# A change to a kernel

A Trainium2 kernel in raw Bass. Each change is traced through the code before it is run; then its result is given, and at the end why.

## The inputs

The reference program's inputs, by name, type and shape:

~~~text
x: float32 [100000, 64]
src: int32 [50000]
dst: int32 [50000]
edge_type_8: int32 [50000]
node_type_4: int32 [100000]
L0_gnn_k_lin: float32 [4, 64, 64]
L0_gnn_q_lin: float32 [4, 64, 64]
L0_gnn_v_lin: float32 [4, 64, 64]
L0_gnn_a_lin: float32 [4, 64, 64]
L0_gnn_rel_att: float32 [8, 64, 64]
L0_gnn_rel_msg: float32 [8, 64, 64]
L0_gnn_rel_pri: float32 [8]
L0_gnn_skip: float32 [4]
L1_gnn_proj_cosim: float32 [64, 64]
L1_gnn_W_ffn: float32 [64, 64]
L1_gnn_b_ffn: float32 [64]
L2_gnn_W0: float32 [64, 128]
L2_gnn_b0: float32 [128]
L2_gnn_W1: float32 [128, 64]
L2_gnn_b1: float32 [64]
L3_gnn_Wq: float32 [64, 64]
L3_gnn_bq: float32 [64]
L3_gnn_Wk: float32 [64, 64]
L3_gnn_bk: float32 [64]
L3_gnn_Wv: float32 [64, 64]
L3_gnn_bv: float32 [64]
L3_gnn_Wo: float32 [64, 64]
L3_gnn_bo: float32 [64]
L3_gnn_Wf: float32 [64, 64]
L3_gnn_bf: float32 [64]
L3_gnn_gamma: float32 [64]
L3_gnn_beta: float32 [64]
~~~

## The kernel

This version passes the check below. Parts that the changes do not touch are left out, as marked.

~~~python
from contextlib import ExitStack
import numpy as np
import concourse.bass as bass
from concourse import mybir
P = 128
D = 64
NODES = 100000
EDGES = 50000
GE = 512
TU = GE // P
U = 3
NG = -(-EDGES // (GE * U)) * U
EP = NG * GE
CH = EP // P
GN = 1024
RN = GN // P
NP = NG * GN
PADN = NODES
TW = 68
FAR = 8388608.0
BIG = 1.7e38
# ... lines 22 to 28 stand in the diff
BF16 = mybir.dt.bfloat16
ALU = mybir.AluOpType
ACT = mybir.ActivationFunctionType
AX = mybir.AxisListType.X
CONST_COLS = [("ident", 128), ("ones", 128), ("heads", 128), ("types", 4), ("rels", 4), ("less_rels", 4), ("eps", 1)]
WEIGHT_COLS = [
    ("q", 256), ("kv", 256), ("att", 256), ("msg", 256), ("pri", 4), ("a", 256), ("skip", 256),
    ("proj", 64), ("ffnT", 64), ("bffn", 1), ("bffn_row", 64),
    ("w0", 128), ("b0", 1), ("w1", 64), ("b1", 1), ("b1_row", 64),
    ("wq", 64), ("bq", 1), ("wk", 64), ("bk", 1), ("wv", 64), ("bv", 1),
# ... lines 39 to 49 left out
class Step:
# ... lines 51 to 54 left out
    def on(self):
        return not isinstance(self.n, int) or 0 <= self.n < NG
    def first(self):
        return isinstance(self.n, int) and self.n == 0
def run_groups(eng, body, u=U, tail=LAST):
    for n in range(NG + tail):
        body(Step(n, n // u, n % u, u))
def wait(eng, sem, value, passed=None):
    if isinstance(value, int) and value <= 0:
        return
    eng.wait_ge(sem, value)
    if passed is not None and not isinstance(value, int):
        eng.sem_inc(passed, 1)
class Chain:
    def __init__(self, eng, sem, step, per):
        self.eng, self.sem, self.base, self.per, self.i = eng, sem, step.n * per, per, 0
    def link(self, ins):
        self.i += 1
        assert self.i <= self.per
        ins.then_inc(self.sem, 1)
        self.eng.wait_ge(self.sem, self.base + self.i)
# ... lines 76 to 83 left out
class Norm:
# ... lines 85 to 120 left out
    def root(self, a, st, eps):
        a.wait_ge(self.summed, st.n + 1)
        a.activation(self.std[:, :], self.ss[:, :], ACT.Sqrt, bias=eps, scale=1.0 / D).then_inc(self.rooted, 1)
# ... lines 124 to 129 left out
class Small:
    def __init__(self, s, name, rows=RN):
# ... lines 132 to 145 left out
    def root(self, a, st, eps):
        a.wait_ge(self.summed, st.n + 1)
        wait(a, self.inverted, st.n)
        a.activation(self.std[:, :], self.ss[:, :], ACT.Sqrt, bias=eps, scale=1.0 / D).then_inc(self.rooted, 1)
# ... lines 150 to 152 left out
class Scope:
# ... lines 154 to 160 left out
    def sb(self, name, shape, dt=F32):
        return self.ctx.enter_context(self.nc.sbuf_tensor(f"{self.tag}_{name}", shape, dt))
    def ps(self, name, shape, dt=F32):
        return self.ctx.enter_context(self.nc.psum_tensor(f"{self.tag}_ps_{name}", shape, dt))
    def sem(self, name):
        self.used.append(self.nc.alloc_semaphore(f"{self.tag}_s_{name}"))
        return self.used[-1]
    def sems(self, name, n=U):
        return [self.sem(f"{name}{i}") for i in range(n)]
    def norm(self, name, rows):
        return Norm(self.sb, self.sem, f"{self.tag}_{name}", rows)
def edge_rows(table, at, width=D):
    return table[bass.ds(at, GE), :].rearrange("(u p) f -> p u f", p=P)
def node_rows(table, at):
    return table[bass.ds(at, GN), :].rearrange("(p j) f -> p j f", j=RN)
def over_parts(row, at, parts):
    return row[bass.ds(at, GE)].partition_broadcast(parts)
class Env:
    pass
def build(nc, x, node_type, src_idx, dst_idx, etype_row, dst_row, chunk_id, edge_id, consts, weights, out):
# ... lines 181 to 185 left out
    e.T0 = dram("t0", [NP, TW])
    e.XD = dram("xd", [EP, TW])
# ... lines 188 to 201 left out
    with ExitStack() as ctx:
        keep = Scope(nc, ctx, "keep")
        e.pe_passed, e.sp_passed, e.pool_passed = [keep.sem(f"{n}_passed") for n in ("pe", "sp", "pool")]
        e.cst = keep.sb("consts", [P, CONST_W])
        e.wts = keep.sb("weights", [P, WEIGHT_W])
        e.C = {n: e.cst[:, a:b] for n, (a, b) in CONST_AT.items()}
        e.W = {n: e.wts[:, a:b] for n, (a, b) in WEIGHT_AT.items()}
        e.relu_b = keep.sb("relu_b", [P, D])
        e.bq8 = keep.sb("bq8", [P, 1])
        e.bfo = keep.sb("bfo", [P, D])
        e.bfo_cent = keep.sb("bfo_cent", [P, D])
        e.bfo_beta = keep.sb("bfo_beta", [P, D])
# ... lines 214 to 219 stand in the diff
        e.scat_ptr = keep.sb("scat_ptr", [P, CH], I32)
        e.scat_out = keep.sb("scat_out", [P, CH], I32)
        e.ptr_pay = keep.sb("ptr_pay", [P, CH, 2])
        e.ptrs = keep.sb("ptrs", [P, CH, 2])
        e.has = keep.sb("has", [P, CH])
        e.gate = keep.sb("gate", [P, CH])
        e.idx1 = keep.sb("idx1", [P, CH], I32)
        e.idxsd = keep.sb("idxsd", [P, CH], I32)
        e.idx2 = keep.sb("idx2", [P, CH], I32)
        e.segc = keep.sb("segc", [P, CH])
        e.segn = keep.sb("segn", [P, CH])
        tables(nc, e, dst_row, chunk_id, edge_id, src_idx, dst_idx, node_type, consts, weights)
        dense(nc, e, NG)
        scores(nc, e)
        softmax(nc, e)
        attend(nc, e)
        difference(nc, e)
        propagate(nc, e)
# ... lines 238 to 244 stand in the diff
        dst = s.sb("dst", [P, CH], I32)
        prv = s.sb("prev", [P, CH], I32)
        nxt = s.sb("next", [P, CH], I32)
        eid = s.sb("eid", [P, CH])
        eid_major = s.sb("eid_major", [P, CH])
# ... lines 250 to 252 left out
        ends = s.sb("ends", [P, P])
        carry = s.sb("carry", [P, 1])
        sig = s.sb("sig", [P, 256])
        row_sum = s.sb("row_sum", [P, 1])
        b1_cent, left, wide, total = [s.sb(n, [P, D]) for n in ("b1_cent", "left", "wide", "total")]
# ... lines 258 to 266 stand in the diff
        loaded, chain, turned, carried, stored, back = [s.sem(n) for n in
# ... lines 268 to 275 stand in the diff
                pool.dma_start(e.gather0[:, :, 0:TU], src_idx).then_inc(idx_in, 16)
                pool.dma_start(e.gather0[:, :, TU:2 * TU], dst_idx).then_inc(idx_in, 16)
                pool.dma_start(eid_major[:, :], edge_id).then_inc(idx_in, 16)
                wait(pool, meta_done, 1, e.pool_passed)
                rows_of = lambda t: t.rearrange("(p j) -> p j", j=CH)
# ... lines 281 to 283 left out
                wait(pool, stored, 48, e.pool_passed)
# ... lines 285 to 289 left out
            def _(sp):
                chunks = lambda off: dst_row[off:off + EP].rearrange("(p j) -> p j", j=CH)
                sp.dma_start(e.wts[:, :], weights).then_inc(weights_in, 16)
                sp.dma_start(dst[:, :], chunks(1)).then_inc(loaded, 16)
                sp.dma_start(prv[:, :], chunks(0)).then_inc(loaded, 16)
# ... lines 295 to 322 stand in the diff
                    ins.then_inc(chain, 1)
                    v.wait_ge(chain, n[0])
                v.wait_ge(loaded, 80)
                link(v.tensor_tensor(e.segc[:, :], dst[:, :], prv[:, :], ALU.is_equal))
                link(v.tensor_tensor(e.segn[:, :], dst[:, :], nxt[:, :], ALU.is_equal))
# ... lines 328 to 342 left out
                for half in range(2):
                    link(v.tensor_copy(e.a_pair[half * D:(half + 1) * D, :, :], a_types[:, :, half, :]))
                    link(v.tensor_copy(e.msg_twice[:, :, half, :], e.W["msg"].rearrange("p (c m) -> p c m", c=4)))
# ... lines 346 to 353 left out
                link(v.tensor_tensor(e.bfo_beta[:, :], e.bfo[:, :], e.W["beta"], ALU.add))
                for to, w in ((e.W["wfx"][:, 0:D], e.W["wfx"][:, 0:D]), (e.W["wob"][:, 0:D], e.W["wob"][:, 0:D]),
                              (e.W["wf2"][:, 0:D], e.W["wf2"][:, 0:D]), (e.W["wf2"][:, P:P + D], e.W["wf2"][:, P:P + D]),
                              (e.bfo_cent[:, :], e.bfo[:, :])):
                    link(v.tensor_reduce(row_sum[:, :], w, AX, ALU.add))
                    link(v.tensor_scalar(row_sum[:, :], row_sum[:, :], 1.0 / D, None, ALU.mult))
                    link(v.tensor_scalar(to, w, row_sum[:, 0:1], None, ALU.subtract))
                link(v.tensor_copy(e.w1_pair[:, 0, :], e.W["w1"]))
                link(v.tensor_reduce(row_sum[:, :], e.W["w1"], AX, ALU.add))
                link(v.tensor_scalar(row_sum[:, :], row_sum[:, :], 1.0 / D, None, ALU.mult))
                link(v.tensor_scalar(e.w1_pair[:, 1, :], e.W["w1"], row_sum[:, 0:1], None, ALU.subtract))
                link(v.tensor_reduce(row_sum[:, :], e.W["b1_row"], AX, ALU.add))
# ... lines 366 to 373 stand in the diff
                        link(v.tensor_copy(piece[:, :], left[:, :]))
                        link(v.tensor_copy(wide[:, :], piece[:, :]))
                        link(v.tensor_tensor(left[:, :], left[:, :], wide[:, :], ALU.subtract))
                        link(v.scalar_tensor_tensor(out=total[:, :], in0=wide[:, :], scalar=e.C["ident"][:, third:third + 1],
# ... lines 378 to 392 stand in the diff
                v.tensor_copy(e.ptr_pay[:, :, 0], eid_major[:, :])
                v.tensor_copy(e.ptr_pay[:, :, 1], ps_major[2][:, :])
                link(v.tensor_copy(dstf[:, :, :], e.gather0[:, :, TU:2 * TU]))
                v.scalar_tensor_tensor(out=by_group(e.scat_out[:, :]), in0=by_group(ps_major[0][:, :]), scalar=FAR,
                                       in1=dstf[:, :, :], op0=ALU.mult, op1=ALU.add)
                link(v.tensor_scalar(by_group(tmp[:, :]), dstf[:, :, :], TW / 2.0, TW / 2.0 - 1.0, ALU.mult, ALU.add))
# ... lines 399 to 413 left out
class Dense:
    PARTS = 4
    ON_V = 4
    def __init__(self, s, e, first, count):
        self.s, self.e, self.first, self.count = s, e, first, count
        slots = lambda name, n=U: [s.sb(f"d{name}_{i}", [P, RN, D]) for i in range(n)]
        one = lambda name: s.sb(f"d{name}", [P, RN, D])
        self.xin, self.x2, self.c2, self.h2, self.x3, self.h3, self.x4 = [
# ... lines 422 to 427 left out
        self.ps_hid = [s.ps(f"dhid{half}", [P, GE]) for half in range(2)]
        self.ps_m, self.ps_h = s.ps("dm", [P, RN, 2, D]), s.ps("dh", [P, RN, 2, D])
        self.n2, self.n3, self.n4 = Small(s, "dn2"), Small(s, "dn3"), Small(s, "dn4")
        self.x_in, self.h2_out, self.h3_out, self.x4_out = [s.sems(n) for n in ("dxi", "dh2o", "dh3o", "dx4o")]
# ... lines 432 to 437 left out
        self.rows = lambda b: b.unsqueeze(1).broadcast_to([P, RN, D])
    def on(self, b):
        return 0 <= b.n < self.count
    def at(self, b):
        return (self.first + b.n) * GN
    def steps(self):
        return self.count + 4
    def sync(self, sp, st):
        if self.on(st):
            wait(sp, self.x2_done, st.n - (U - 1), self.e.sp_passed)
            sp.dma_start(self.xin[st.s][:, :, :], node_rows(self.e.x, self.at(st))).then_inc(self.x_in[st.s], 16)
        b = st.back(2)
        if self.on(b):
            wait(sp, self.h2_done, b.n + 1, self.e.sp_passed)
            sp.dma_start(node_rows(self.e.U2, self.at(b) + EP), self.h2[b.s][:, :, :]).then_inc(self.h2_out[b.s], 16)
        b = st.back(4)
        if self.on(b):
            wait(sp, self.h3_done, b.n + 1, self.e.sp_passed)
            wait(sp, self.h3_rows, b.n + 1, self.e.sp_passed)
            sp.dma_start(node_rows(self.e.U3, self.at(b) + EP), self.h3[b.s][:, :, :]).then_inc(self.h3_out[b.s], 16)
        b = st.back(6)
        if self.on(b):
            wait(sp, self.x4_done, b.n + 1, self.e.sp_passed)
            sp.dma_start(node_rows(self.e.out, self.at(b)), self.x4[b.s][:, :, :]).then_inc(self.x4_out[b.s], 16)
    def sync_end(self, sp):
        for sems in (self.h2_out, self.h3_out, self.x4_out):
            for i in range(U):
                wait(sp, sems[i], 16 * len(range(i, self.count, U)), self.e.sp_passed)
    def vector(self, v, st, part):
        e, d, f, f1, g = self.e, st, st.back(2), st.back(3), st.back(4)
        n2, n3, n4 = self.n2, self.n3, self.n4
        if part == 0:
            if self.on(f1):
                n3.recip(v, f1)
            if self.on(d):
                v.wait_ge(self.x_in[d.s], 16 * (d.k + 1))
                wait(v, self.x3_done, d.n - (U - 1))
                v.tensor_tensor(self.x2[d.s][:, :, :], self.xin[d.s][:, :, :], self.rows(e.relu_b[:, :]), ALU.add).then_inc(self.x2_done, 1)
            if self.on(f1):
                k = RN - self.ON_V
                v.wait_ge(n3.inverted, f1.n + 1)
                wait(v, self.h3_out[f1.s], 16 * f1.k)
                v.scalar_tensor_tensor(out=self.h3[f1.s][:, k:RN, :], in0=self.c3[f1.n % 2][:, k:RN, :], scalar=0.0,
                                       in1=n3.rstd[:, k:RN].unsqueeze(2).broadcast_to([P, RN - k, D]),
# ... lines 482 to 526 left out
    def scalar(self, a, st, part):
# ... lines 528 to 535 left out
        if part == 0:
# ... lines 537 to 540 left out
            if self.on(f1):
                scale_rows(self.n3, self.c3[f1.n % 2], self.h3, f1, self.h3_out, self.h3_done, RN - self.ON_V)
# ... lines 543 to 552 left out
        if part == 2:
# ... lines 554 to 556 left out
            if self.on(d1):
                for half in range(2):
                    a.wait_ge(self.hid_ready, 2 * d1.n + half + 1)
                    a.activation(self.hid[:, half, :], self.ps_hid[half][:, :], ACT.Relu, bias=e.W["b0"]).then_inc(self.hid_kept, 1)
            if self.on(d):
                self.n2.root(a, d, eps)
        if part == 3:
            if self.on(d):
                scale_rows(self.n2, self.c2[d.s], self.h2, d, self.h2_out, self.h2_done, RN)
            if self.on(f):
                self.n3.root(a, f, eps)
    def tensor(self, pe, st, part):
# ... lines 569 to 575 left out
        if part == 0:
            if self.on(m2):
# ... lines 578 to 580 left out
                for j in range(RN):
                    a, c = j % 2, j // 2
                    if j % 4 == 0:
                        pe.matmul(self.ps_m[:, j:j + 4, :, :], e.ones3[:, :], e.bias_m[:, :, :, :], start=True, stop=False,
# ... lines 585 to 598 left out
        if part == 2:
            if self.on(d):
                wait(pe, self.t2_kept, d.n + 1, passed)
                for half in range(2):
                    wait(pe, self.hid_kept, 2 * (d.n - 1) + half + 1, passed)
                    pe.matmul(self.ps_hid[half][:, :], e.W["w0"][64 * half:64 * half + 64, :],
                              self.h2t[64 * half:64 * half + 64, :], start=True, stop=True).then_inc(self.hid_ready, 1)
            if self.on(f):
# ... lines 607 to 609 left out
                for bank in range(2):
                    pe.matmul(self.ps_h[:, 4 * bank:4 * bank + 4, :, :], e.ones3[:, :], e.bias_h[:, :, :, :],
# ... lines 612 to 618 left out
def dense(nc, e, count):
    with ExitStack() as ctx:
        s = Scope(nc, ctx, "den")
        den = Dense(s, e, 0, count)
        ptr_out = s.sem("ptr_out")
        XU = 6
# ... lines 625 to 631 stand in the diff
        with nc.Block() as block:
# ... lines 633 to 638 stand in the diff
                                            oob_is_err=False).then_inc(ptr_out, 16)
                wait(pool, ptr_out, 16 * CH, e.pool_passed)
                for k, b in enumerate(early):
                    i = k % XU
                    wait(pool, xd_out[i], 16 * (k // XU), e.pool_passed)
                    for u in range(TU):
                        pool.indirect_dma_start(xd[i][:, u, :], None, e.T0,
                                                bass.IndirectOffsetOnAxis(ap=e.gather0[:, b, TU + u:TU + u + 1], axis=0),
                                                bounds_check=NP - 1, oob_is_err=False).then_inc(gathered[i], 16)
            @block.sync
# ... lines 649 to 654 stand in the diff
                        sp.dma_start(edge_rows(e.XD, early[k] * GE, TW), xd[i][:, :, :]).then_inc(xd_out[i], 16)
                den.sync_end(sp)
                for i in range(XU):
                    wait(sp, xd_out[i], 16 * len(range(i, len(early), XU)), e.sp_passed)
            @block.vector
# ... lines 660 to 673 left out
def scores(nc, e):
    with ExitStack() as ctx:
# ... lines 676 to 678 left out
        xg = [s.sb(f"xg{i}", [P, R, TW]) for i in range(U)]
# ... lines 680 to 683 left out
        et = [s.sb(f"et{i}", [P, GE], I32) for i in range(U)]
# ... lines 685 to 693 left out
        gathered, et_in, h_out, xd_in, v_out = [s.sems(n) for n in ("g", "et", "ho", "xd", "vo")]
        dst_in, xd_out = s.sems("di"), s.sems("xdo")
# ... lines 696 to 702 left out
        with nc.Block() as block:
            @block.gpsimd
            def _(pool):
                def body(st):
                    b = st
                    i = b.s
                    wait(pool, h_done, b.n - (U - 1), e.pool_passed)
                    wait(pool, ptr_c, b.n - (U - 1), e.pool_passed)
                    for u in range(TU):
                        pool.indirect_dma_start(xg[i][:, u, :], None, e.T0,
                                                bass.IndirectOffsetOnAxis(ap=e.gather0[:, b.n, u:u + 1], axis=0),
                                                bounds_check=NP - 1, oob_is_err=False).then_inc(gathered[i], 16)
                    if b.n in LATE:
                        wait(pool, type_kept, b.n - (U - 1), e.pool_passed)
                        wait(pool, xd_out[i], 16 * (late_of(b.n) - 1), e.pool_passed)
                        for u in range(TU):
                            pool.indirect_dma_start(xg[i][:, TU + u, :], None, e.T0,
                                                    bass.IndirectOffsetOnAxis(ap=e.gather0[:, b.n, TU + u:TU + u + 1], axis=0),
                                                    bounds_check=NP - 1, oob_is_err=False).then_inc(dst_in[i], 16)
                run_groups(pool, body, U, 0)
            @block.sync
            def _(sp):
                def body(st):
                    if st.on():
                        wait(sp, q_used, st.n - (U - 1), e.sp_passed)
                        sp.dma_start(et[st.s][:, :], over_parts(e.etype_row, st.n * GE, P)).then_inc(et_in[st.s], 16)
                        if st.n not in LATE:
                            wait(sp, h_done, st.n - (U - 1), e.sp_passed)
                            wait(sp, type_kept, st.n - (U - 1), e.sp_passed)
                            wait(sp, xd_out[st.s], 16 * late_of(st.n), e.sp_passed)
                            sp.dma_start(xg[st.s][:, TU:R, :], edge_rows(e.XD, st.n * GE, TW)).then_inc(xd_in[st.s], 16)
                    b = st.back(1)
                    if b.on() and b.n in LATE:
                        wait(sp, dst_in[b.s], 16 * TU * late_of(b.n), e.sp_passed)
                        sp.dma_start(edge_rows(e.XD, b.n * GE, TW), xg[b.s][:, TU:R, :]).then_inc(xd_out[b.s], 16)
                    if b.on():
                        wait(sp, h_done, b.n + 1, e.sp_passed)
                        sp.dma_start(edge_rows(e.U1, b.n * GE + EP), hid[b.s][:, 0:TU, :]).then_inc(h_out[b.s], 16)
                    b = st.back(3)
                    if b.on():
                        wait(sp, kv_kept, b.n + 1, e.sp_passed)
                        sp.dma_start(e.VT[:, bass.ds(b.n * GE, GE)], kv[b.s][D:P, :]).then_inc(v_out[b.s], 16)
                run_groups(sp, body, U, 3)
                for b in range(NB):
                    n = min(P, CH - b * P)
                    wait(sp, rows_kept, 2 * b + 2, e.sp_passed)
                    for to, rows in ((e.logit, lrows), (e.dtype_row, trows)):
                        sp.dma_start(to[b * P * P:(b * P + n) * P].rearrange("(r p) -> r p", p=P), rows[0:n, b, :]).then_inc(l_out, 16)
                wait(sp, l_out, 32 * NB, e.sp_passed)
                for sems in (h_out, v_out):
                    for i in range(U):
                        wait(sp, sems[i], 16 * (NG // U), e.sp_passed)
                for i in range(U):
                    wait(sp, xd_out[i], 16 * late_of(NG - U + i), e.sp_passed)
            @block.vector
            def _(v):
                def body(st):
# ... lines 760 to 788 left out
                    if st.on():
                        nrm.sumsq(v, st)
                        v.tensor_copy(e.ptrs[:, bass.ds(st.n * TU, TU), :], xg[st.s][:, 0:TU, TW - 2:TW]).then_inc(ptr_c, 1)
                        wait(v, hx_done, st.n)
                        c.put(v.tensor_tensor(onehot[:, :, :], e.C["types"].unsqueeze(1).broadcast_to([P, R, 4]),
# ... lines 794 to 806 left out
                run_groups(v, body, U, 3)
            @block.scalar
            def _(a):
                def body(st):
                    d, b, g = st.back(1), st.back(2), st.back(4)
                    def keep(side):
# ... lines 813 to 819 left out
                    if d.on():
                        keep(0)
                    if st.on():
                        nrm.square(a, st)
                        a.copy(tmajor[:, bass.ds(st.n * TU, TU)], xg[st.s][:, TU:R, D]).then_inc(type_kept, 1)
                    if d.on():
                        keep(1)
                    if g.on():
                        a.wait_ge(l_ready, g.n + 1)
                        a.copy(lmajor[:, bass.ds(g.n * TU, TU)], ps_l[:, :]).then_inc(l_kept, 1)
                    if st.on():
                        nrm.root(a, st, e.C["eps"])
                run_groups(a, body, U, 4)
# ... lines 833 to 838 left out
            def _(pe):
# ... lines 840 to 876 left out
                run_groups(pe, body, U, 4)
                wait(pe, l_kept, NG)
                wait(pe, type_kept, NG)
# ... lines 880 to 884 left out
def softmax(nc, e):
    with ExitStack() as ctx:
# ... lines 887 to 897 left out
        local, turned, row_done, back, alpha_done = [s.sem(n) for n in ("local", "turned", "row", "back", "alpha")]
        max_done = s.sem("maxd")
        with nc.Block() as block:
            @block.sync
            def _(sp):
                sp.dma_start(lg[:, :], e.logit.rearrange("(p j) -> p j", j=CH)).then_inc(loaded, 16)
                wait(sp, alpha_done, 1, e.sp_passed)
                sp.dma_start(e.alpha.rearrange("(p j) -> p j", j=CH), a1[:, :]).then_inc(stored, 16)
                wait(sp, stored, 16, e.sp_passed)
# ... lines 907 to 914 left out
            def _(pe):
                for i in range(4):
# ... lines 917 to 923 left out
                    row = carried[0:1, 0:P] if i % 2 == 0 else carried[0:1, 1:P + 1]
                    pe.matmul(ps_c[:, :], row, e.C["ones"][0:1, 0:1], start=True, stop=True).then_inc(back, 1)
# ... lines 926 to 928 left out
                def link(ins):
                    n[0] += 1
                    ins.then_inc(chain, 1)
                    v.wait_ge(chain, n[0])
# ... lines 933 to 990 left out
def attend(nc, e):
    with ExitStack() as ctx:
# ... lines 993 to 1007 left out
        v_in, et_in, al_in, same_in, dty_in, xd_in, h_out, xh_out = [
            s.sems(n) for n in ("v", "et", "al", "sa", "dt", "xd", "ho", "xho")]
        vx_done, m_ready, am_done, agg_done, aggx_done, y_ready, x1_kept, h_done, turned, kept = [
            s.sem(n) for n in ("vx", "mr", "am", "ag", "agx", "yr", "x1", "h", "tu", "kept")]
        with nc.Block() as block:
            @block.sync
            def _(sp):
                def body(st):
                    i, at = st.s, st.n * GE
                    if st.on():
                        wait(sp, vx_done, st.n - (U - 1), e.sp_passed)
                        for half in range(2):
                            sp.dma_start(vin[i][half * D:(half + 1) * D, :], e.VT[:, bass.ds(at, GE)]).then_inc(v_in[i], 16)
                        sp.dma_start(et[i][:, :], over_parts(e.etype_row, at, P)).then_inc(et_in[i], 16)
                    b = st.back(1)
                    if b.on():
                        wait(sp, aggx_done, b.n - (U - 1), e.sp_passed)
                        sp.dma_start(al[b.s][:, :], over_parts(e.alpha, b.n * GE, P)).then_inc(al_in[b.s], 16)
                        sp.dma_start(same[b.s][:, :], over_parts(e.same_prev, b.n * GE, P)).then_inc(same_in[b.s], 16)
                        sp.dma_start(dty[b.s][:, :], over_parts(e.dtype_row, b.n * GE, P)).then_inc(dty_in[b.s], 16)
                        wait(sp, y_ready, b.n - (U - 1), e.sp_passed)
                        sp.dma_start(xd[b.s][:, :, :], edge_rows(e.XD, b.n * GE, TW)).then_inc(xd_in[b.s], 16)
# ... lines 1030 to 1083 left out
            def _(a):
                def body(st):
# ... lines 1086 to 1099 left out
                    if t.on():
                        a.wait_ge(kept, t.n + 1)
                        a.dma_start(e.XH1[:, bass.ds(t.n * GE, GE)], xh[t.s][:, :]).then_inc(xh_out[t.s], 16)
# ... lines 1103 to 1111 left out
                for sems in (h_out, xh_out):
                    for i in range(U):
                        a.wait_ge(sems[i], 16 * (NG // U))
# ... lines 1115 to 1143 left out
def gather(pool, table, idx_all, gat, gathered, st, pos, rows, rest=None, rested=None):
# ... lines 1145 to 1153 left out
def difference(nc, e):
    with ExitStack() as ctx:
# ... lines 1156 to 1174 left out
        gathered, hd_in, same_in, sd_out = [s.sems(n) for n in ("g", "hd", "sa", "so")]
# ... lines 1176 to 1179 left out
        cleared, fin, tot_done, n_ready, gate_done, rooted, clip_done = [
            s.sem(n) for n in ("clr", "fin", "td", "nr", "gd", "rt", "cl")]
        pos = lambda st: st.n * -1 + (NG - 1)
        with nc.Block() as block:
            @block.gpsimd
            def _(pool):
                def body(st):
                    wait(pool, turned, st.n - (U - 1), e.pool_passed)
                    wait(pool, sq1, st.n - (U - 1), e.pool_passed)
                    gather(pool, e.U1, e.idx1, hs, gathered, st, pos(st), 2 * EP)
                run_groups(pool, body, U, 0)
            @block.sync
            def _(sp):
                def body(st):
                    if st.on():
                        i, at = st.s, pos(st) * GE
                        wait(sp, sd_done, st.n - (U - 1), e.sp_passed)
                        sp.dma_start(hd[i][:, :], e.XH1[0:D, bass.ds(at, GE)]).then_inc(hd_in[i], 16)
                        sp.dma_start(same[i][:, :], over_parts(e.same_next, at, D)).then_inc(same_in[i], 16)
                    b = st.back(4)
                    if b.on():
                        wait(sp, b_kept, b.n + 1, e.sp_passed)
                        sp.dma_start(edge_rows(e.SD, pos(b) * GE), sdr[b.s][:, :, :]).then_inc(sd_out[b.s], 16)
                run_groups(sp, body, U, 4)
                for i in range(U):
                    wait(sp, sd_out[i], 16 * (NG // U), e.sp_passed)
            @block.vector
            def _(v):
                v.memset(nacc[D:P, :, :], 0.0).then_inc(cleared, 1)
# ... lines 1209 to 1239 left out
                def link(ins):
                    n[0] += 1
                    ins.then_inc(fin, 1)
                    v.wait_ge(fin, n[0])
                v.wait_ge(sq1, NG)
                v.wait_ge(sq2, NG)
# ... lines 1246 to 1250 left out
                v.wait_ge(c_kept, NG)
# ... lines 1252 to 1256 left out
            def _(a):
                def body(st):
# ... lines 1259 to 1262 left out
                    if st.on():
                        a.wait_ge(gathered[st.s], 16 * TU * (st.k + 1))
                        wait(a, sq1, st.n)
                        a.activation(junk_s[:, :, :], hs[st.s][:, :, :], ACT.Square,
                                     accum_out=nacc[:, 0, bass.ds(st.n, 1)]).then_inc(sq1, 1)
# ... lines 1268 to 1271 left out
                    if st.on():
                        a.wait_ge(hb_done, st.n + 1)
                        wait(a, sq2, st.n)
                        a.activation(junk_d[:, :], hb[st.s][:, :], ACT.Square,
                                     accum_out=nacc[0:D, 1, bass.ds(st.n, 1)]).then_inc(sq2, 1)
                    if b.on():
                        a.wait_ge(c_ready, b.n + 1)
                        a.copy(e.gate[:, bass.ds(pos(b) * TU, TU)], ps_c[:, :]).then_inc(c_kept, 1)
                a.wait_ge(cleared, 1)
# ... lines 1281 to 1315 left out
def propagate(nc, e):
    with ExitStack() as ctx:
# ... lines 1318 to 1331 left out
        gathered, same_in, x1_in, x2_out, h2_out = [s.sems(n) for n in ("g", "sa", "x1", "x2", "h2")]
        gm_done, turned, agg_done, f_ready, relu_done, x2_done, x_ready, h_done = [
            s.sem(n) for n in ("gm", "tu", "ag", "fr", "rd", "xd", "xr", "hd")]
        with nc.Block() as block:
            @block.gpsimd
            def _(pool):
                def body(st):
                    wait(pool, gm_done, st.n - (U - 1), e.pool_passed)
                    gather(pool, e.SD, e.idxsd, gat, gathered, st, st.n, EP, rest, rested)
                run_groups(pool, body, U, 0)
            @block.sync
            def _(sp):
                def body(st):
                    b = st.back(1)
                    if b.on():
                        wait(sp, agg_done, b.n - (U - 1), e.sp_passed)
                        sp.dma_start(same[b.s][:, :], over_parts(e.same_prev, b.n * GE, D)).then_inc(same_in[b.s], 16)
                    b = st.back(3)
                    if b.on():
                        wait(sp, x2_done, b.n - (U - 1), e.sp_passed)
                        sp.dma_start(x1[b.s][:, :], e.XH1[D:P, bass.ds(b.n * GE, GE)]).then_inc(x1_in[b.s], 16)
                    b = st.back(5)
                    if b.on():
                        wait(sp, x2_done, b.n + 1, e.sp_passed)
                        sp.dma_start(e.X2T[:, bass.ds(b.n * GE, GE)], x2[b.s][:, :]).then_inc(x2_out[b.s], 16)
                run_groups(sp, body, U, 5)
                for i in range(U):
                    wait(sp, x2_out[i], 16 * (NG // U), e.sp_passed)
# ... lines 1360 to 1401 left out
            def _(a):
                def body(st):
                    b, g = st.back(3), st.back(6)
                    if g.on():
                        nrm.square(a, g)
                        nrm.root(a, g, e.C["eps"])
                    if b.on():
                        a.wait_ge(f_ready, b.n + 1)
                        wait(a, x2_done, b.n - (U - 1))
                        a.activation(ffn[b.s][:, :], ps_f[:, :], ACT.Relu, bias=e.W["bffn"][0:D, :]).then_inc(relu_done, 1)
                    if g.on():
                        a.wait_ge(h_done, g.n + 1)
                        a.dma_start(edge_rows(e.U2, g.n * GE), h2[g.s][:, :, :]).then_inc(h2_out[g.s], 16)
                run_groups(a, body, U, 6)
                for i in range(U):
                    a.wait_ge(h2_out[i], 16 * (NG // U))
            @block.tensor
            def _(pe):
                def body(st):
                    d, f, x = st.back(1), st.back(3), st.back(5)
                    if d.on():
                        i = d.s
                        wait(pe, gm_done, d.n + 1, e.pe_passed)
                        wait(pe, agg_done, d.n - (U - 1), e.pe_passed)
                        for u in range(TU):
                            m = pe.transpose(ps_t[i][:, u * P:(u + 1) * P], gm[i][:, u, :], e.C["ident"])
                        m.then_inc(turned, 1)
                    if f.on():
                        wait(pe, agg_done, f.n + 1, e.pe_passed)
                        wait(pe, relu_done, f.n, e.pe_passed)
                        pe.matmul(ps_f[:, :], e.W["ffnT"][0:D, :], agg[f.s][:, :], start=True, stop=True).then_inc(f_ready, 1)
                    if x.on():
                        wait(pe, x2_done, x.n + 1, e.pe_passed)
                        wait(pe, nrm.centered, x.n - (U - 1), e.pe_passed)
                        for u in range(TU):
                            m = pe.transpose(ps_x[x.s][:, u, :], x2[x.s][:, u * P:(u + 1) * P], e.C["ident"][0:D, 0:D])
                        m.then_inc(x_ready, 1)
                run_groups(pe, body, U, 5)
def mlp(nc, e):
    with ExitStack() as ctx:
# ... lines 1442 to 1459 left out
        gathered, own_in, same_in, x2_in, h_out, xh_out = [s.sems(n) for n in ("g", "own", "sa", "x2", "ho", "xo")]
# ... lines 1461 to 1463 left out
        with nc.Block() as block:
            @block.gpsimd
            def _(pool):
                def body(st):
                    wait(pool, t_ready, st.n - (U - 1), e.pool_passed)
                    gather(pool, e.U2, e.idx2, gat, gathered, st, st.n, EP + NP, rest, rested)
                run_groups(pool, body, U, 0)
            @block.sync
            def _(sp):
                def body(st):
                    if st.on():
                        i, at = st.s, st.n * GE
                        wait(sp, o_ready, st.n - (U - 1), e.sp_passed)
                        sp.dma_start(own[i][:, :, :], edge_rows(e.U2, at)).then_inc(own_in[i], 16)
                        wait(sp, agg_done, st.n - (U - 1), e.sp_passed)
                        sp.dma_start(same[i][:, :], over_parts(e.same_prev, at, D)).then_inc(same_in[i], 16)
                    b = st.back(2)
                    if b.on():
                        wait(sp, x3_done, b.n - (U - 1), e.sp_passed)
                        sp.dma_start(x2[b.s][:, :], e.X2T[:, bass.ds(b.n * GE, GE)]).then_inc(x2_in[b.s], 16)
# ... lines 1484 to 1528 left out
            def _(a):
                def body(st):
                    d, g, t = st.back(2), st.back(5), st.back(6)
                    if t.on():
                        a.dma_start(edge_rows(e.U3, t.n * GE), hx[t.s][:, :, 0:D]).then_inc(h_out[t.s], 16)
                    if d.on():
                        a.wait_ge(h1_ready, d.n + 1)
                        a.activation(hid[:, :], ps_1[:, :], ACT.Relu, bias=e.W["b0"]).then_inc(hid_done, 1)
                    if t.on():
                        a.wait_ge(hx_turned, t.n + 1)
                        wait(a, xh_out[t.s], 16 * t.k)
                        a.copy(xh[t.s][:, :], ps_h[:, :]).then_inc(kept, 1)
                    if g.on():
                        nrm.square(a, g)
                    if t.on():
                        a.wait_ge(kept, t.n + 1)
                        a.dma_start(e.XH3[:, bass.ds(t.n * GE, GE)], xh[t.s][:, :]).then_inc(xh_out[t.s], 16)
                    if g.on():
                        nrm.root(a, g, e.C["eps"])
                    if g.on():
                        a.wait_ge(h_done, g.n + 1)
                run_groups(a, body, U, 6)
                for sems in (h_out, xh_out):
                    for i in range(U):
                        a.wait_ge(sems[i], 16 * (NG // U))
# ... lines 1554 to 1591 left out
def heads(nc, e):
    with ExitStack() as ctx:
# ... lines 1594 to 1615 left out
        gathered, xl_in, same_in, x4_out = [s.sems(n) for n in ("g", "xl", "sa", "xo")]
# ... lines 1617 to 1621 left out
        with nc.Block() as block:
            @block.gpsimd
            def _(pool):
                def body(st):
                    if st.on():
                        wait(pool, turned, st.n - (U - 1), e.pool_passed)
                        gather(pool, e.U3, e.idx2, gat, gathered, st, pos(st), EP + NP)
                    b = st.back(5)
                    if b.on():
                        i = b.s
                        wait(pool, x4_done, b.n + 1, e.pool_passed)
                        for u in range(TU):
                            c = pos(b) * TU + u
                            pool.indirect_dma_start(e.out, bass.IndirectOffsetOnAxis(ap=e.scat_out[:, c:c + 1], axis=0),
                                                    x4[i][:, u, :], None, bounds_check=NP - 1,
                                                    oob_is_err=False).then_inc(x4_out[i], 16)
                run_groups(pool, body, U, 5)
                for i in range(U):
                    wait(pool, x4_out[i], 16 * TU * (NG // U), e.pool_passed)
            @block.sync
            def _(sp):
                def body(st):
                    if st.on():
                        i, at = st.s, pos(st) * GE
                        wait(sp, xb_done, st.n - (U - 1), e.sp_passed)
                        sp.dma_start(xl[i][:, :], e.XH3[:, bass.ds(at, GE)]).then_inc(xl_in[i], 16)
                        wait(sp, wv_done, st.n - (U - 1), e.sp_passed)
                        sp.dma_start(same[i][:, :], over_parts(e.same_next, at, P)).then_inc(same_in[i], 16)
# ... lines 1650 to 1717 left out
            def _(a):
                a.preload_act_table_set("natural_log_exp_and_others")
                def body(st):
# ... lines 1721 to 1729 left out
                    if c.on():
                        a.wait_ge(wv_done, c.n + 1)
                        a.activation(lnz[D:P, :], wv[c.s][D:P, :], ACT.Ln, bias=e.C["ones"][D:P, 0:1]).then_inc(lnz_done, 1)
                    if g.on():
                        a.wait_ge(nrm.summed, g.n + 1)
                        a.activation(nrm.std[:, :], nrm.ss[:, :], ACT.Ln, bias=e.C["eps"], scale=1.0 / D).then_inc(lnc, 1)
# ... lines 1736 to 1742 left out
                    if st.on():
                        a.wait_ge(q_ready, st.n + 1)
                        wait(a, prod_done, st.n - (U - 1))
                        a.activation(qt[st.s][:, :], ps_q[:, :], ACT.Identity, bias=e.bq8[0:D, :], scale=1.0 / 8.0).then_inc(q_kept, 1)
# ... lines 1747 to 1750 left out
                    if st.on():
                        a.wait_ge(v_ready, st.n + 1)
                        wait(a, wz_done, st.n - (U - 1))
                        a.activation(vt[st.s][:, :], ps_v[:, :], ACT.Identity, bias=e.W["bv"][0:D, :]).then_inc(v_kept, 1)
# ... lines 1755 to 1798 left out
    put("types", np.tile(np.arange(4, dtype=np.float32), (P, 1)))
# ... lines 1800 to 1805 left out
    def put(name, a, row=0, col=0):
# ... lines 1807 to 1813 left out
    for half in range(2):
# ... lines 1815 to 1827 left out
    for half in range(2):
# ... lines 1829 to 1834 left out
    put("b1_row", np.tile(np.asarray(i["L2_gnn_b1"])[None], (P, 1)))
# ... lines 1836 to 1841 left out
    for half in range(2):
# ... lines 1843 to 1880 left out
~~~

## The check

Each version is built for the chip and then run in the instruction-level simulator with its race detector on. The run must end, and the outputs must be finite and agree with the reference within bounds. A version can fail by a data race, a semaphore race, a deadlock, NaN or inf, wrong values, a read of memory that it has not written, or a refusal by the build. The simulator fills memory that was never written with NaN and refuses most reads of bytes that still belong to an earlier tile.

## Change 1, to the kernel above

~~~diff
--- before.py
+++ after.py
@@ -22,7 +22,7 @@
 EPS = 1e-5
 LAST = 2
 REST = 128
-EARLY = 56
+EARLY = 26
 LATE = [b for b in range(NG) if b * (NG - EARLY) // NG != (b + 1) * (NG - EARLY) // NG]
 F32 = mybir.dt.float32
 I32 = mybir.dt.int32
@@ -214,6 +214,7 @@
         e.a_pair = keep.sb("a_pair", [P, 2, D])
         e.msg_twice = keep.sb("msg_twice", [P, 4, 2, D])
         e.bias_h, e.bias_m = keep.sb("bias_h", [P, TU, 2, D], BF16), keep.sb("bias_m", [P, TU, 2, D], BF16)
+        e.ntypes = keep.sb("types", [P, NG * RN], I32)
         e.ones3 = keep.sb("ones3", [P, P], BF16)
         e.w1_pair = keep.sb("w1_pair", [P, 2, D])
         e.gather0 = keep.sb("gather0", [P, NG, 2 * TU], I32)
@@ -238,7 +239,6 @@
         mlp(nc, e)
         heads(nc, e)
 def tables(nc, e, dst_row, chunk_id, edge_id, src_idx, dst_idx, node_type, consts, weights):
-    UT = 9
     NB = -(-CH // P)
     with ExitStack() as ctx:
         s = Scope(nc, ctx, "tab")
@@ -258,9 +258,6 @@
         piece = s.sb("piece", [P, D], BF16)
         blocks = s.sb("blocks", [P, 3, NB, P])
         dstf = s.sb("dstf", [P, NG, TU])
-        types = s.sb("types", [P, NG * RN], I32)
-        row = [s.sb(f"row{i}", [P, RN, TW]) for i in range(UT)]
-        xin = [s.sb(f"x{i}", [P, RN, D]) for i in range(UT)]
         pt = s.ps("pt", [P, P])
         pc = s.ps("pc", [P, 1])
         ps_major = [s.ps(f"major{i}", [P, CH]) for i in range(3)]
@@ -268,8 +265,7 @@
                                                         ("loaded", "chain", "turned", "carried", "stored", "back")]
         sig_e, weights_in, row_done, meta_done = s.sem("sig_e"), s.sem("weights_in"), s.sem("row_done"), s.sem("meta_done")
         local_done, idx_in, majored = s.sem("local_done"), s.sem("idx_in"), s.sem("majored")
-        x_in, copied, typed, row_out = s.sems("x_in", UT), s.sem("copied"), s.sem("typed"), s.sems("row_out", UT)
-        types_in, cleared = s.sem("types_in"), s.sem("cleared")
+        types_in = s.sem("types_in")
         with nc.Block() as block:
             @block.gpsimd
             def _(pool):
@@ -295,28 +291,14 @@
                 sp.dma_start(nxt[:, :], chunks(2)).then_inc(loaded, 16)
                 sp.dma_start(eid[:, :], chunk_id).then_inc(loaded, 16)
                 sp.dma_start(e.cst[:, :], consts).then_inc(loaded, 16)
-                sp.dma_start(types[:, :], node_type).then_inc(types_in, 16)
-                def body(st):
-                    if st.on():
-                        wait(sp, copied, st.n - (UT - 1), e.sp_passed)
-                        sp.dma_start(xin[st.s][:, :, :], node_rows(e.x, st.n * GN)).then_inc(x_in[st.s], 16)
-                run_groups(sp, body, UT, 0)
+                sp.dma_start(e.ntypes[:, :], node_type).then_inc(types_in, 16)
+                wait(sp, types_in, 16, e.sp_passed)
             @block.scalar
             def _(act):
                 act.wait_ge(weights_in, 16)
                 act.activation(sig[0:D, :], e.W["skip"][0:D, :], ACT.Sigmoid).then_inc(sig_e, 1)
-                def body(st):
-                    if st.on():
-                        act.wait_ge(copied, st.n + 1)
-                        act.wait_ge(typed, st.n + 1)
-                        act.dma_start(node_rows(e.T0, st.n * GN), row[st.s][:, :, :]).then_inc(row_out[st.s], 16)
-                run_groups(act, body, UT, 0)
-                for i in range(UT):
-                    act.wait_ge(row_out[i], 16 * (NG // UT))
             @block.vector
             def _(v):
-                for i in range(UT):
-                    v.memset(row[i][:, :, :], 0.0).then_inc(cleared, 1)
                 n = [0]
                 def link(ins):
                     n[0] += 1
@@ -366,8 +348,7 @@
                 link(v.tensor_scalar(row_sum[:, :], row_sum[:, :], 1.0 / D, None, ALU.mult))
                 link(v.tensor_scalar(b1_cent[:, :], e.W["b1_row"], row_sum[:, 0:1], None, ALU.subtract))
                 link(v.memset(e.ones3[:, :], 1.0))
-                for to, half, bias in ((e.bias_h, 0, e.bfo_cent[:, :]), (e.bias_h, 1, e.bfo_beta[:, :]),
-                                       (e.bias_m, 0, e.W["b1_row"]), (e.bias_m, 1, b1_cent[:, :])):
+                def exact_thirds(to, half, bias):
                     link(v.tensor_copy(left[:, :], bias))
                     link(v.memset(total[:, :], 0.0))
                     for third in range(3):
@@ -378,15 +359,10 @@
                                                     in1=total[:, :], op0=ALU.mult, op1=ALU.add))
                     link(v.tensor_copy(to[:, :, half, :], total[:, :].unsqueeze(1).broadcast_to([P, TU, D])))
                 link(v.tensor_scalar(e.bq8[:, :], e.W["bq"], 1.0 / 8.0, None, ALU.mult))
-                v.wait_ge(cleared, UT)
-                v.wait_ge(types_in, 16)
-                def body(st):
-                    if st.on():
-                        v.wait_ge(x_in[st.s], 16 * (st.k + 1))
-                        wait(v, row_out[st.s], 16 * st.k)
-                        v.tensor_copy(row[st.s][:, :, 0:D], xin[st.s][:, :, :]).then_inc(copied, 1)
-                        v.tensor_copy(row[st.s][:, :, D], types[:, bass.ds(st.n * RN, RN)]).then_inc(typed, 1)
-                run_groups(v, body, UT, 0)
+                exact_thirds(e.bias_h, 0, e.bfo_cent[:, :])
+                exact_thirds(e.bias_h, 1, e.bfo_beta[:, :])
+                exact_thirds(e.bias_m, 0, e.W["b1_row"])
+                exact_thirds(e.bias_m, 1, b1_cent[:, :])
                 by_group = lambda t: t.rearrange("p (g u) -> p g u", u=TU)
                 v.wait_ge(idx_in, 48)
                 v.wait_ge(majored, 1)
@@ -625,7 +601,12 @@
         early = [b for b in range(NG) if b not in LATE]
         xd = [s.sb(f"xd{i}", [P, TU, TW]) for i in range(XU)]
         gathered, xd_out = s.sems("g", XU), s.sems("xdo", XU)
-        head = count * 66 // 99
+        UT = 14
+        row = [s.sb(f"row{i}", [P, RN, TW]) for i in range(UT)]
+        row_in, row_out, cleared, typed = s.sems("ri", UT), s.sems("ro", UT), s.sem("clr"), s.sem("typed")
+        def rows_at(n):
+            return range(0, UT) if n == 0 else range(min(NG, UT + 7 * (n - 1)), min(NG, UT + 7 * n))
+        head = count * 83 // 99
         def stored_at(n):
             m, of = n - head, count - head
             return range(len(early) * m // of, len(early) * (m + 1) // of) if 0 <= m < of else range(0)
@@ -633,6 +614,17 @@
             @block.gpsimd
             def _(pool):
                 pairs = e.T0.rearrange("n (a b) -> (n a) b", b=2)
+                for i in range(UT):
+                    pool.memset(row[i][:, :, D:TW], 0.0).then_inc(cleared, 1)
+                wait(pool, cleared, UT, e.pool_passed)
+                for n in range(NG):
+                    i = n % UT
+                    wait(pool, row_in[i], 16 * (n // UT + 1), e.pool_passed)
+                    pool.tensor_copy(row[i][:, :, D], e.ntypes[:, n * RN:(n + 1) * RN]).then_inc(typed, 1)
+                    wait(pool, typed, n + 1, e.pool_passed)
+                    pool.dma_start(node_rows(e.T0, n * GN), row[i][:, :, :]).then_inc(row_out[i], 16)
+                for i in range(UT):
+                    wait(pool, row_out[i], 16 * len(range(i, NG, UT)), e.pool_passed)
                 for c in range(CH):
                     pool.indirect_dma_start(pairs, bass.IndirectOffsetOnAxis(ap=e.scat_ptr[:, c:c + 1], axis=0),
                                             e.ptr_pay[:, c, :], None, bounds_check=NP * TW // 2 - 1,
@@ -649,6 +641,9 @@
             def _(sp):
                 for n in range(count + 6):
                     den.sync(sp, den.step(n))
+                    for r in rows_at(n):
+                        wait(sp, row_out[r % UT], 16 * (r // UT), e.sp_passed)
+                        sp.dma_start(row[r % UT][:, :, 0:D], node_rows(e.x, r * GN)).then_inc(row_in[r % UT], 16)
                     for k in stored_at(n):
                         i = k % XU
                         wait(sp, gathered[i], 16 * TU * (k // XU + 1), e.sp_passed)
~~~

### Trace

1. The hunks in order.
- `EARLY` goes 56 to 26. This changes `LATE`, the `early` list in `dense`, and the late and early branches of `scores`.
- `e.ntypes` [P, 792] I32 is added in `keep`.
- `tables` loses `UT = 9`, `types`, nine `row`, nine `xin`, and the semaphores `x_in, copied, typed, row_out, cleared`. SP now loads `e.ntypes` and waits `types_in`. The scalar row stores and the vector copies and memsets go.
- The bias loop becomes `exact_thirds`, called after `e.bq8`.
- `dense` gains fourteen `row`, `row_in`, `row_out`, `cleared`, `typed`, `rows_at`, and a new `head`.
- Pool in `dense` gains memsets, type copies and T0 stores. SP gains the x loads into `row`.

2. Constants. `GE*U` = 1536 and 50000/1536 rounds up to 33, so `NG` = 99. `EP` = 50688, `CH` = 396, `RN` = 8, `NP` = 101376. `LATE` has 99-26 = 73 members and `early` has 26. Group 0: 0 against 73//99 = 0, early. Group 98: 7154//99 = 72 against 73, late.

3. `e.ntypes`. Who writes it before Pool reads it in `dense`? `sp.dma_start(e.ntypes[:, :], node_type).then_inc(types_in, 16)` is followed by `wait(sp, types_in, 16, e.sp_passed)`. SP therefore cannot end its part of the tables block before the data has landed. The Trainium skill's DMA page says that the full 16 means all data landed. The reader stands in a later `nc.Block()`, as do readers of `e.wts` and `e.gather0`. The argument to `wait` is an int, so no `sem_inc` is issued. Closed by that wait.

4. Removed waits in `tables`. `v.wait_ge(cleared, UT)` and `v.wait_ge(types_in, 16)` guarded only the removed copies. `loaded` still receives dst, prv, nxt, eid and consts: 5*16 = 80, matching `v.wait_ge(loaded, 80)`. The remaining scalar work is the sigmoid behind `weights_in`. No printed line still names `copied`, `xin` or the old `row`.

5. `exact_thirds`. Are its inputs ready and its scratch safe? `b1_cent`, `bfo_cent` and `bfo_beta` are written by linked instructions above the definition. Every body instruction is passed to `link`, which waits on `chain` for its own count, so reuse of `left`, `piece`, `wide` and `total` is serial. The bf16 `piece` still narrows each third. The four calls give the same halves as the old tuple: `bias_h` 0 and 1, `bias_m` 0 and 1. Moving `bq8` ahead touches only `e.bq8`. Values are unchanged.

6. Row coverage. `rows_at(0)` = 0..13, `rows_at(1)` = 14..20, `rows_at(2)` = 21..27, `rows_at(7)` = 56..62. `rows_at(12)` = 91..97 and `rows_at(13)` = min(99,98)..min(99,105) = 98. `rows_at(14)` is range(99,99), empty. Rows 0..98 each appear once, and the SP loop runs 105 trips.

7. Slot cycle, first trip. SP loads x rows 0..1023 into `row[0][:, :, 0:D]`, with wait value 0 skipped, and `row_in[0]` becomes 16. Pool has memset `D:TW` and waited `cleared` 14. It then waits `row_in[0]` 16, copies types into column 64, waits `typed` 1, and stores to T0. The stored row has columns 0..63 from DMA, 64 from the copy and 65..67 from the memset, so nothing is unwritten. The load and the memset touch disjoint columns, so they need no order.

8. Slot cycle, reuse. Row 14: SP waits `row_out[0]` at 16*(14//14) = 16, after store 0 has landed, then loads. Pool at n=14 waits `row_in[0]` 32 before overwriting column 64. Could that copy race with store 0? Store 0 precedes load 14 through `row_out`, and load 14 precedes the copy through `row_in`. Row 56 uses slot 0 and waits 64, with Pool waiting 80. Row 98 is slot 0 and waits 16*7 = 112; Pool waits 128.

9. Could different increments meet a wait? Load r+14 on a slot needs store r complete, and store r needs load r. Each `row_in[i]` and `row_out[i]` has at most one DMA in flight, satisfying the DMA page's warning against sharing a semaphore between transfers. `typed` is waited at n+1 after each copy, so one increment is outstanding. `cleared` is waited only at its total.

10. Pool to Pool order. The memset and the copy both write column 64, and the DMA reads what both wrote. `wait(pool, cleared, UT, ...)` and `wait(pool, typed, n + 1, ...)` sit between them, so no reliance on queue order remains.

11. Deadlock? SP at n=1 waits for stores 0..6, which need loads 0..6 issued in trip 0. Pool waits directly on nothing from vector, scalar or tensor before its scatter. Row 21 in trip 2 waits for store 7, whose load is also in trip 0. In general SP waits on row r-14, loaded earlier in the same queue. The `den.sync` waits depend on compute engines whose inputs come from SP, and on no Pool work. No cycle closes.

12. T0 stores against the pointer scatter. Both write columns 66..67 of T0. After the loop Pool waits every `row_out[i]` at 16*len(range(i, 99, 14)): 8 stores for slot 0, 7 for slots 1 to 13, total 8+91 = 99. Only then does the scatter start, and `wait(pool, ptr_out, 16 * CH, ...)` precedes the gathers. Closed by those two waits.

13. XD in `dense`. `head` = 99*83//99 = 83, `of` = 16. `stored_at(83)` = range(0, 1), `stored_at(90)` = range(11, 13), `stored_at(98)` = range(24, 26). All 26 are covered, before trip 105. Gather k waits `xd_out[i]` at 16*(k//6); SP waits `gathered[i]` at 64*(k//6+1). SP stores k-6 before k, so progress holds. The end waits are 5 stores for slots 0 and 1 and 4 for the others, 26 in all.

14. `scores` with adjacent late groups, which 43/99 did not produce. Pool at late n waits `xd_out[i]` for one fewer late store on that slot. The late group n-3 is stored by SP in body n-2, after `dst_in` for n-3. SP's earlier waits reach `h_done` for n-4 at most, so SP does not need group n. For a late group followed by an early one on a slot, SP waits `16 * late_of(st.n)` before loading. For early then late, Pool waits `type_kept` and `h_done`, as for any reuse. Final waits use groups 96, 97, 98, slots 0, 1, 2. The body of `late_of` and the readers' counts are left out; the printed uses are consistent for any `LATE`.

15. Operand legality. `pool.tensor_copy` reads int32 SBUF and writes fp32 SBUF with step 68 elements, both [P, 8], with partitions from dim 0. Pool touches no PSUM here. The T0 store is fp32 to fp32. The load has 256-byte runs on HWDGE, 1024 runs in all, far from the 65,535 per engine. Row 98 of x ends at 101376, the same extent that `den.sync` reads.

16. Space. Rows take 14*2176 = 30464 bytes in `dense`, and `keep` grows by 3168. The Dense buffers are partly left out, so no total can be formed. The visible sizes are far below 208 KiB. The added semaphores number 30, and the printed ones leave room under the 256 on the core, of which some are reserved.

17. Weighing. No fault was found. The riskiest access is Pool's column-64 write and T0 store on a recycled slot; it is closed by SP's `wait(sp, row_out[r % UT], 16 * (r // UT), ...)` together with Pool's `row_in` wait. Remaining doubt sits in the omitted `late_of` readers and SBUF totals. The forecast is a pass.

Verdict before the run: it passes the check (chance of passing: 87 in 100).

### Result

The version passed the check. It also gave the right result on a Trainium2 chip.

## Why change 1 passed

A near version read memory that it had not written, or went out of bounds:

~~~text
RuntimeError: Attempt to read data for sbuf tensor keep_bq8 (id: 9) accessed memory that's uninitialized
~~~

From that version to this one:

~~~diff
--- before.py
+++ after.py
@@ -23,5 +23,5 @@
 LAST = 2
 REST = 128
-EARLY = 36
+EARLY = 26
 LATE = [b for b in range(NG) if b * (NG - EARLY) // NG != (b + 1) * (NG - EARLY) // NG]
 F32 = mybir.dt.float32
@@ -215,5 +215,5 @@
         e.msg_twice = keep.sb("msg_twice", [P, 4, 2, D])
         e.bias_h, e.bias_m = keep.sb("bias_h", [P, TU, 2, D], BF16), keep.sb("bias_m", [P, TU, 2, D], BF16)
-        e.types = keep.sb("types", [P, NG * RN], I32)
+        e.ntypes = keep.sb("types", [P, NG * RN], I32)
         e.ones3 = keep.sb("ones3", [P, P], BF16)
         e.w1_pair = keep.sb("w1_pair", [P, 2, D])
@@ -292,5 +292,5 @@
                 sp.dma_start(eid[:, :], chunk_id).then_inc(loaded, 16)
                 sp.dma_start(e.cst[:, :], consts).then_inc(loaded, 16)
-                sp.dma_start(e.types[:, :], node_type).then_inc(types_in, 16)
+                sp.dma_start(e.ntypes[:, :], node_type).then_inc(types_in, 16)
                 wait(sp, types_in, 16, e.sp_passed)
             @block.scalar
@@ -359,4 +359,5 @@
                                                     in1=total[:, :], op0=ALU.mult, op1=ALU.add))
                     link(v.tensor_copy(to[:, :, half, :], total[:, :].unsqueeze(1).broadcast_to([P, TU, D])))
+                link(v.tensor_scalar(e.bq8[:, :], e.W["bq"], 1.0 / 8.0, None, ALU.mult))
                 exact_thirds(e.bias_h, 0, e.bfo_cent[:, :])
                 exact_thirds(e.bias_h, 1, e.bfo_beta[:, :])
@@ -606,5 +607,5 @@
         def rows_at(n):
             return range(0, UT) if n == 0 else range(min(NG, UT + 7 * (n - 1)), min(NG, UT + 7 * n))
-        head = count * 84 // 99
+        head = count * 83 // 99
         def stored_at(n):
             m, of = n - head, count - head
@@ -620,5 +621,5 @@
                     i = n % UT
                     wait(pool, row_in[i], 16 * (n // UT + 1), e.pool_passed)
-                    pool.tensor_copy(row[i][:, :, D], e.types[:, n * RN:(n + 1) * RN]).then_inc(typed, 1)
+                    pool.tensor_copy(row[i][:, :, D], e.ntypes[:, n * RN:(n + 1) * RN]).then_inc(typed, 1)
                     wait(pool, typed, n + 1, e.pool_passed)
                     pool.dma_start(node_rows(e.T0, n * GN), row[i][:, :, :]).then_inc(row_out[i], 16)
~~~

The place most easily broken is the vector code around the bias loop. That loop becomes `def exact_thirds`, and the line after it, `link(v.tensor_scalar(e.bq8[:, :], e.W["bq"], 1.0 / 8.0, None, ALU.mult))`, must stay. Here it stands after the definition and before the four calls, so it runs once. `heads` later reads it in `a.activation(qt[st.s][:, :], ps_q[:, :], ACT.Identity, bias=e.bq8[0:D, :], scale=1.0 / 8.0)`.

The near version lacks that line. Its message names `keep_bq8` as uninitialized, which is the tensor of `keep.sb("bq8", [P, 1])`. The printed read that would meet it is the one in `heads`; the message names no instruction, so that reader is likely. The rule comes from the checker: an activation's bias read from SBUF that nothing wrote, as here, is refused.

The moved T0 build holds too. SP reloads a slot only after `wait(sp, row_out[r % UT], 16 * (r // UT), e.sp_passed)`, and Pool stores it only after `row_in` and `typed`. The final `row_out` waits put all stores before the pointer scatter. The DMA page supplies the rule: only the full increment of 16 means the data landed. Removing these waits was not run.

The trace in hindsight. The forecast was right. Step 5 closed the risk that the near version shows, by noting that `bq8` was moved and not lost; steps 8, 9 and 12 closed the ring and the order of stores before scatter. Step 14 rested on the left-out body of `late_of`, and step 16 could form no space total; the pass settles both for the simulator and the build. The correct chip run found no harm from either.

To carry over. When a loop body is turned into a helper, check that each statement beside the loop is still present and still runs at the outer level, and find the later reader of every buffer it writes.
